# A change to a kernel

A Trainium2 kernel in raw Bass for eight cores. Each change is traced through the code before it is run; then its result is given, and at the end why.

## The inputs

From the reference program:

~~~python
kernel_name = 'mk_prb_d1_jaxref_1024_67583b'
def setup_inputs(seed: int = 0):
    np.random.seed(seed)
    _w = jnp.asarray
    def _L0_attn_setup():
        import jax, jax.numpy as jnp
        import numpy as np
        B, S, D = (4, 4096, 1024)
        key = jax.random.key(seed)
        ks = jax.random.split(key, 7)
        scale = 1.0 / np.sqrt(D)
        return {'x': jax.random.normal(ks[0], (B, S, D), dtype=jnp.float32), 'Wk': jax.random.normal(ks[1], (D, D), dtype=jnp.float32) * scale, 'bk': jax.random.normal(ks[2], (D,), dtype=jnp.float32) * scale, 'Wv': jax.random.normal(ks[3], (D, D), dtype=jnp.float32) * scale, 'bv': jax.random.normal(ks[4], (D,), dtype=jnp.float32) * scale, 'Wq': jax.random.normal(ks[5], (D, D), dtype=jnp.float32) * scale, 'bq': jax.random.normal(ks[6], (D,), dtype=jnp.float32) * scale}
    _L0_attn_in = _L0_attn_setup()
    def _L0_ffn_setup():
        import jax, jax.numpy as jnp
        import numpy as np
        import math
        D_IN = 1024
        FEATURES = (4096, 4096, 1024)
        BATCH, SEQ = (8, 2048)
        def _conn_dense(kernel_bool, x):
            w = jnp.where(kernel_bool, jnp.float32(1.0), jnp.float32(-1.0))
            return x @ w
        key = jax.random.key(seed)
        kx, kk0, kk1, kk2 = jax.random.split(key, 4)
        x = jax.random.normal(kx, (BATCH, SEQ, D_IN), dtype=jnp.float32)
        k0 = jax.random.randint(kk0, (2 * D_IN, FEATURES[0]), 0, 2).astype(jnp.bool_)
        k1 = jax.random.randint(kk1, (FEATURES[0], FEATURES[1]), 0, 2).astype(jnp.bool_)
        k2 = jax.random.randint(kk2, (FEATURES[1], FEATURES[2]), 0, 2).astype(jnp.bool_)
        s0 = jnp.asarray(1.0 / math.sqrt(2 * D_IN), dtype=jnp.float32)
        s1 = jnp.asarray(1.0 / math.sqrt(FEATURES[0]), dtype=jnp.float32)
        s2 = jnp.asarray(1.0 / math.sqrt(FEATURES[1]), dtype=jnp.float32)
        return {'x': x, 'k0': k0, 'k1': k1, 'k2': k2, 's0': s0, 's1': s1, 's2': s2}
    _L0_ffn_in = _L0_ffn_setup()
    _d = {
        "L0_attn_x": _L0_attn_in["x"],
        "L0_attn_Wk": _L0_attn_in["Wk"],
        "L0_attn_bk": _L0_attn_in["bk"],
        "L0_attn_Wv": _L0_attn_in["Wv"],
        "L0_attn_bv": _L0_attn_in["bv"],
        "L0_attn_Wq": _L0_attn_in["Wq"],
        "L0_attn_bq": _L0_attn_in["bq"],
        "L0_ffn_k0": _L0_ffn_in["k0"],
        "L0_ffn_k1": _L0_ffn_in["k1"],
        "L0_ffn_k2": _L0_ffn_in["k2"],
        "L0_ffn_s0": _L0_ffn_in["s0"],
        "L0_ffn_s1": _L0_ffn_in["s1"],
        "L0_ffn_s2": _L0_ffn_in["s2"],
    }
    _x0 = _d["L0_attn_x"]
    _d["L0_attn_x"] = jax.random.normal(jax.random.fold_in(jax.random.key(seed), 1), (4, 8192, 1024), dtype=_x0.dtype)
    del _x0
    return _d
~~~

## The kernel

This version passes the check below. Parts that the changes do not touch are left out, as marked.

~~~python
import math
import numpy as np
import ml_dtypes
from contextlib import ExitStack
import concourse.bass as bass
import concourse.mybir as mybir
from concourse.bass_utils import run_bass_kernel_spmd
from concourse.alu_op_type import AluOpType as OP
F32 = mybir.dt.float32
BF16 = mybir.dt.bfloat16
U8 = mybir.dt.uint8
U16 = mybir.dt.uint16
F16 = mybir.dt.float16
F8 = mybir.dt.float8e4
AF = mybir.ActivationFunctionType
BF = ml_dtypes.bfloat16
D = 1024
NB = 512
NMB = 4
NDK = 8
TST = 512
NTC = 4
NST = 8
TC = NST * TST
# ... lines 25 to 28 left out
PROJ = ("kR", "kI", "vR", "vI", "qR", "qI")
N_LN = 2 * NST
def ln_own(t):
    return t + NST
X_WIDE = (NST + 1) * NTC
def x_slot(c):
    return c % 10 if c < X_WIDE else (c - X_WIDE) % 6
def x_before(c):
    same = [e for e in range(c) if x_slot(e) == x_slot(c)]
    return len(same), same[-1] if same else None
N_FOLD = 12
W_BUF = (0, 1, 2, 3, 4, 0, 1, 2, 3, 4, 2, 3)
def w_before(n):
    same = [m for m in range(n) if W_BUF[m] == W_BUF[n]]
    return len(same), same[-1] if same else None
CH_BCOL = 32
CH_BROW = 33
CH_SCOL = 53
CH_CARRY = 54
CH_OWN = 55
CH_END = CH_OWN + 24 * NST
def ch_fold(n):
    return 4 * n + (5 if n >= 8 else 0)
def ch_own(t, i):
    return CH_OWN + 24 * t + i
def cols(mb, ri):
    at = mb // 2 * 512 + ri * 256 + mb % 2 * 128
    return slice(at, at + 128)
GRAM_A = ((0, 0, 512, 0, 0), (0, 512, 1024, 0, 512),
          (1, 128, 640, 1, 0), (1, 640, 1024, 1, 512), (7, 896, 1024, 1, 896),
          (2, 256, 768, 3, 0), (2, 768, 1024, 3, 512), (6, 768, 1024, 3, 768))
GRAM_B = ((4, 512, 1024, 2, 0), (3, 384, 896, 2, 512))
GRAM_C = ((3, 896, 1024, 0, 0), (5, 640, 1024, 0, 128))
LOWER = (((7, 0, 0), (6, 1, 0), (2, 1, 768)), ((5, 0, 0), (3, 0, 640), (4, 1, 0), (1, 1, 512)))
GSCALE = 2.0 ** -8
ORDER = ("P1", "P2", "P6", "P5", "P7", "P4", "P3")
BANK = {"P1": 0, "P6": 0, "P7": 0, "P4": 0, "P2": 1, "P5": 2, "P3": 2}
OPENS = ("P1", "P2", "P5")
LAYERS = [(0, 0), (1, 0)]
# ... lines 68 to 70 left out
PAIRS = (4, 4, 1)
CHUNKS = (28, 56, 14)
# ... lines 73 to 79 left out
N_STEP, N_QUAD, N_CHUNK = _s, _q, _c
RING = 6
C1 = 2.0 ** -8
def step_of(layer, t, pair, prod, q):
    return STEP0[(layer, t)] + 14 * pair + 2 * ORDER.index(prod) + q
def layer_end(layer, t):
    return STEP0[(layer, t)] + 14 * PAIRS[layer]
def c21_before(quad):
    n = [0, 0]
    for lay in LAYERS:
        k = min(max(quad - QUAD0[lay], 0), 2 * PAIRS[lay[0]])
        n[lay[0] == 2] += k
    return n
PROD_AT = {"P1": 0, "P2": 1, "P4": 2, "P7": 3, "P5": 4, "P3": 5, "P6": 6}
def chunk_used(n):
    lay = max((x for x in LAYERS if CHUNK0[x] <= n), key=lambda x: CHUNK0[x])
    i = n - CHUNK0[lay]
    if lay[0] == 0:
        return STEP0[lay] + 2 * i + 2
    if lay[0] == 1:
        return STEP0[lay] + i + 1
    return STEP0[lay] + 2 * (i // 2) + 2
UNITS = ([(0, mh, m) for mh in range(4) for m in range(2)]
# ... lines 103 to 105 left out
N_TERN, FIRST_UNITS = 8, 6
# ... lines 107 to 112 left out
SUM_SPOTS = {p: _u + i for i, p in enumerate(_places[:-1])}
SPOTS = {p: _u + i for i, p in enumerate(_places[1:])}
assert _u + len(SPOTS) == len(UNITS)
TERN = (0, 0, 0, 1, 0, 1, 0, 1)
TERN_BEFORE = [max((x for x in range(u) if TERN[x] == TERN[u]), default=-1) for u in range(N_TERN)]
LATE = ((), (0,), (1,), (2, 3))
def host_consts():
    e = np.arange(512)[:, None].astype(np.float64)
    trig = np.zeros((2, 512, 512))
    G = np.zeros((NMB, 2, 128, 512))
    c = 1.0 / (D * np.sqrt(D))
    for eo in range(2):
# ... lines 125 to 136 left out
def build_nc():
    nc = bass.Bass("TRN2", target_bir_lowering=False)
    x_own = nc.dram_tensor("x_own", [TC, D], F32, kind="ExternalInput")
    x_extra = nc.dram_tensor("x_extra", [TC, D], F32, kind="ExternalInput")
    Wmat = nc.dram_tensor("Wmat", [N_FOLD, 128, NDK * 256], F32, kind="ExternalInput")
    bvec = nc.dram_tensor("bvec", [128, 3 * NDK], F32, kind="ExternalInput")
    kraw = nc.dram_tensor("kraw", [HALF0[-1], 128, 4 * 1024], U8, kind="ExternalInput")
    s0r = nc.dram_tensor("s0r", [128, 1], F32, kind="ExternalInput")
    s1r = nc.dram_tensor("s1r", [128, 1], F32, kind="ExternalInput")
    s2r = nc.dram_tensor("s2r", [128, 1], F32, kind="ExternalInput")
    maskr = nc.dram_tensor("maskr", [128, 1], F32, kind="ExternalInput")
    trigm = nc.dram_tensor("trigm", [D, 512], BF16, kind="ExternalInput")
    Gm = nc.dram_tensor("Gm", [D, 512], BF16, kind="ExternalInput")
    identm = nc.dram_tensor("identm", [128, 128], BF16, kind="ExternalInput")
    xn_dram = nc.dram_tensor("xn_dram", [TC, D], F16, kind="Internal")
    xnt_dram = nc.dram_tensor("xnt_dram", [NST, 128, NDK * TST], F16, kind="Internal")
    partial_dram = nc.dram_tensor("partial_dram", [TC, D], BF16, kind="Internal")
    w0c = nc.dram_tensor("w0c", [4, 7, 128, 2 * 4 * 256], F8, kind="Internal")
    w1c = nc.dram_tensor("w1c", [8, 7, 128, 16 * 256], F8, kind="Internal")
    w2c = nc.dram_tensor("w2c", [7, 2, 128, 8 * 512], F8, kind="Internal")
    out = nc.dram_tensor("out", [TC, D], F32, kind="ExternalOutput")
    es = ExitStack()
    def sem(name):
        return es.enter_context(nc.semaphore(name))
    def sb(name, shape, dt):
        return es.enter_context(nc.sbuf_tensor(name, shape, dt))
# ... lines 163 to 172 left out
    s_xnt = [sem(f"s_xnt{i}") for i in range(2)]
# ... lines 174 to 180 left out
    s_mm = sem("s_mm")
# ... lines 182 to 184 left out
    s_red = sem("s_red")
    s_ifft = sem("s_ifft")
    s_step = sem("s_step")
    s_ev = sem("s_ev")
# ... lines 189 to 192 left out
    s_xn = sem("s_xn")
# ... lines 194 to 202 left out
    s_dve = sem("s_dve")
# ... lines 204 to 209 left out
    s_prod = sem("s_prod")
    s_xav = sem("s_xav")
# ... lines 212 to 224 left out
    one_t = sb("one_t", [128, 2], BF16)
# ... lines 226 to 230 left out
    bcol = sb("bcol", [128, 24], F32)
    scol = sb("scol", [128, NDK], F16)
    red = sb("red", [128, 12], F32)
# ... lines 234 to 240 left out
    pd = [es.enter_context(nc.psum_tensor(f"pd{i}", [128, 1024], F32))
          for i in range(4)]
    singles = [pd[2][:, 0:512], pd[2][:, 512:1024], pd[3][:, 0:512], pd[3][:, 512:1024]]
    banks = [[pd[i][:, q * 512:(q + 1) * 512] for q in range(2)] for i in range(3)]
    block = es.enter_context(nc.Block())
    def layout(part, *specs):
        made, pos = {}, 0
        with ExitStack() as stack:
            for at, name, shape, dt, size in specs:
                if at * 1024 > pos:
                    stack.enter_context(nc.sbuf_tensor(f"gap_{part}_{at}", [128, at * 1024 - pos], U8))
                made[name] = stack.enter_context(nc.sbuf_tensor(name, shape, dt))
                pos = (at + size) * 1024
        return made
# ... lines 255 to 263 left out
    lb = layout("b",
                (32, "gram", [128, NDK * D], F16, 16),
                *[(48 + 4 * i, f"prod{i}", [128, 2 * D], BF16, 4) for i in range(2)],
                *[(56 + 2 * i, f"xav{i}", [128, D], BF16, 2) for i in range(2)],
                (80, "brow_k", [1, D], BF16, 2), (82, "brow_v", [1, D], BF16, 2),
                (84, "srow", [1, D], F16, 2), (86, "t16", [1, 512], BF16, 1),
                (192, "xn_t0", [128, NTC * D], F16, 8),
                (200, "xsum", [128, D], F32, 4), (204, "xsum_h", [128, D], F16, 2))
    lc = layout("c",
# ... lines 273 to 304 left out
    wsd, wtmp, trig, xn_x = [la["wsd0"], la["wsd1"]], [la["wtmp0"], la["wtmp1"]], la["trig"], la["xn_x"]
    wtmp += [lw["wtmp2"], lw["wtmp3"], lw["wtmp4"]]
    sA = {p: la["A" + p] for p in "kvq"}
    xn_f = [la["xn_f0"], lc["xn_f1"]]
    raw_t = [lc["raw0"], lc["raw1"]]
    gram, prod, xav = lb["gram"], [lb["prod0"], lb["prod1"]], [lb["xav0"], lb["xav1"]]
    brow, srow, t16 = {"k": lb["brow_k"], "v": lb["brow_v"]}, lb["srow"], lb["t16"]
    z_t = [lc["z0"], lc["z1"]]
    u_t, y_t, kv_t = ([lc[f"{n}{i}"] for i in range(2)] for n in ("u", "y", "kv"))
    proj = [lc[f"proj{i}"] for i in range(NMB)]
# ... lines 315 to 326 left out
    def own_block(t):
        return xn_t if t else lb["xn_t0"]
    def layer_scale(layer):
        return (s_scales[:, 8:9], s_scales[:, 4:5], 1.0)[layer]
    def gram_done(eng):
        eng.wait_ge(s_gram, 7)
    def load_x(eng, c):
        L, j = c // NTC, c % NTC
        src, t = (x_extra, L) if L < NST else (x_own, L - NST)
        row = t * TST + j * 128
        if x_before(c)[0]:
            eng.wait_ge(s_xn, x_before(c)[1] + 1)
        if X_WIDE <= c < X_WIDE + 6:
            eng.wait_ge(s_wsd, 1 + max(n for n in range(N_FOLD) if W_BUF[n] == 2 + x_slot(c) // 2))
        eng.dma_start(xring[x_slot(c)][:], src.ap()[row:row + 128, :]).then_inc(s_xc[x_slot(c)], 16)
    def units_stored(eng, upto):
        for i in range(2):
            eng.wait_ge(s_po[i], 16 * ((upto + 1 - i) // 2))
            eng.wait_ge(s_ps[i], 16 * ((upto + 1 - i) // 2))
    @block.sync
    def _(sync):
        def write_own(t):
            sync.wait_ge(s_xn, 4 * (ln_own(t) + 1))
            sync.dma_start(
                xn_dram.ap()[t * TST:(t + 1) * TST, :].rearrange("(j p) d -> p j d", p=128),
                own_block(t)[:]).then_inc(s_xnw, 16)
        def transpose_own(t):
            sync.wait_ge(s_xnw, 16 * (t + 1))
            if t >= 2:
                sync.wait_ge(s_mm, ch_own(t - 2, 23) + 1)
                sync.wait_ge(s_xts[t % 2], 16 * (t // 2))
            elif t == 1:
                sync.wait_ge(s_wsd, 7)
            for dk in range(NDK):
                sync.dma_start(
                    xn_f[t % 2][:, dk * TST:(dk + 1) * TST],
                    xn_dram.ap()[t * TST:(t + 1) * TST, dk * 128:(dk + 1) * 128],
                    transpose=True).then_inc(s_xnt[t % 2], 16)
        def store_transposed(t):
            sync.wait_ge(s_xnt[t % 2], 16 * 8 * (t // 2 + 1))
            sync.dma_start(xnt_dram.ap()[t], xn_f[t % 2][:]).then_inc(s_xts[t % 2], 16)
        def load_w(n):
            if w_before(n)[0]:
                sync.wait_ge(s_wsd, w_before(n)[1] + 1)
            elif W_BUF[n] >= 2:
                sync.wait_ge(s_xn, X_WIDE if W_BUF[n] > 2 else NST * NTC)
            sync.dma_start(wtmp[W_BUF[n]][:], Wmat.ap()[n]).then_inc(s_w[W_BUF[n]], 16)
        for c in range(24):
            load_x(sync, c)
        sync.dma_start(trig[:], trigm.ap().rearrange("(k p) m -> p k m", p=128)).then_inc(s_const, 16)
        sync.dma_start(ident_t[:], identm.ap()).then_inc(s_const, 16)
        sync.dma_start(braw[:], bvec.ap()).then_inc(s_bias, 16)
# ... lines 379 to 430 left out
    def _(te):
        def free_bank(n):
            if n >= 4:
                te.wait_ge(s_ev, n - 3)
            return singles[n % 4]
        def gram_blocks(group, tb):
            xb = xn_x[:, tb * D:(tb + 1) * D]
            for g, (i, lo, hi, pair, at) in enumerate(group):
                mm = te.matmul(pd[pair][:, at:at + hi - lo], xb[:, i * 128:(i + 1) * 128], xb[:, lo:hi],
                               start=(tb == 0 and at % 512 == 0), stop=(tb == 31), skip_group_check=True)
                if tb == 31 and (g + 1 == len(group) or group[g + 1][3] != pair):
                    mm.then_inc(s_gram, 1)
        for tb in range(32):
            te.wait_ge(s_xn, tb + 1)
# ... lines 445 to 450 left out
        def fold(n):
            te.wait_ge(s_wsd, n + 1)
            ch = ch_fold(n)
            for dm in range(2):
                for eo in range(2):
                    bank = free_bank(ch)
                    for ek in range(4):
                        at = eo * 1024 + ek * 256 + dm * 128
                        mm = te.matmul(bank, wsd[n % 2][:, at:at + 128],
                                       trig[:, (eo * 4 + ek) * 512:(eo * 4 + ek + 1) * 512],
                                       start=(ek == 0), stop=(ek == 3))
                    mm.then_inc(s_mm, 1)
                    ch += 1
        bk = bsd[:].rearrange("p (e b k) -> p e b k", e=2, b=3)
        def bias_columns():
            te.wait_ge(s_bsd, 1)
            bank = free_bank(CH_BCOL)
            for mb in range(NMB):
                for ri in range(2):
                    for ek in range(4):
                        eo = mb // 2
                        cs = cols(mb, ri)
                        at = eo * 2048 + ek * 512 - eo * 512
                        c = 3 * (2 * mb + ri)
                        mm = te.matmul(bank[:, c:c + 3], trig[:, at + cs.start:at + cs.stop], bk[:, eo, :, ek],
                                       start=(mb + ri + ek == 0), stop=(ek == 3), skip_group_check=True)
            mm.then_inc(s_mm, 1)
        def bias_rows():
            for b in range(2):
                for eo in range(2):
                    n = CH_BROW + 2 * b + eo
                    bank = free_bank(n)
                    for ek in range(4):
                        at = eo * 2048 + ek * 512
                        mm = te.matmul(bank[0:1, :], bk[:, eo, b, ek:ek + 1], trig[:, at:at + 512],
                                       start=(ek == 0), stop=(ek == 3))
                    mm.then_inc(s_mm, 1)
        def token_sums():
            te.wait_ge(s_xsh, 1)
            te.wait_ge(s_gv, 2)
            for h in range(2):
                at = pd[0][0:1, 512:1024] if h == 0 else pd[1][0:1, 0:512]
                te.matmul(at, one_t[:, 0:1], xsum_h[:, h * 512:(h + 1) * 512],
                          start=True, stop=True).then_inc(s_gram, 1)
        def lower_rows(rnd):
            for x in range(2):
                for j, pair, at in LOWER[rnd]:
                    if pair == x:
                        for i in range(j):
                            mm = te.matmul(pd[pair][:, at + i * 128: at + (i + 1) * 128],
                                           gram[:, i * D + j * 128: i * D + (j + 1) * 128],
                                           ident_t[:], start=True, stop=True)
                mm.then_inc(s_low, 1)
        te.wait_ge(s_const, 16 * 2)
        te.wait_ge(s_ga, 4)
# ... lines 506 to 509 left out
        for n in range(4, 8):
            fold(n)
        bias_columns()
        bias_rows()
        te.wait_ge(s_gv, 5)
        te.wait_ge(s_srow, 2)
        lower_rows(0)
# ... lines 517 to 523 left out
        bank = free_bank(CH_SCOL)
        for j in range(NDK):
            mm = te.matmul(bank[:, j:j + 1], srow[0:1, j * 128:(j + 1) * 128], one_t[0:1, 0:1],
                           start=True, stop=True)
        mm.then_inc(s_mm, 1)
        def project(t, i):
            p, ri = PROJ[i % 6]
            cs = cols(i // 6, "RI".index(ri))
            bank = free_bank(ch_own(t, i))
            for dk in range(NDK):
                mm = te.matmul(bank, sA[p][:, dk * D + cs.start: dk * D + cs.stop],
                               xn_f[t % 2][:, dk * TST:(dk + 1) * TST], start=(dk == 0), stop=(dk == NDK - 1))
            mm.then_inc(s_mm, 1)
        def carry_sums():
            acc = free_bank(CH_CARRY)
            def reduce(i):
                te.wait_ge(s_prod, i + 1)
                rows = slice(0, 128 if i < NDK else 1)
                for mb in range(NMB):
                    for ri in range(2):
                        cs = cols(mb, ri)
                        te.matmul(acc[:, 4 * ri + mb:4 * ri + mb + 1], prod[i % 2][rows, cs], one_t[rows, 0:1],
                                  start=(i + mb + ri == 0), stop=(i == NDK), skip_group_check=True)
                        mm = te.matmul(acc[:, 8 + mb:9 + mb], prod[i % 2][rows, D + cs.start:D + cs.stop],
                                       one_t[rows, 0:1], start=False, stop=(i == NDK and ri == 1),
                                       skip_group_check=True)
                mm.then_inc(s_red if i < NDK else s_mm, 1)
            te.wait_ge(s_la, 3)
            te.wait_ge(s_lv, 4)
            for i in range(NDK + 1):
                if i >= 2:
                    te.wait_ge(s_xav, i - 1)
                rows = slice(0, 128 if i < NDK else 1)
                for eo in range(2):
                    o = pd[i % 2][rows, eo * 512:(eo + 1) * 512]
                    for j in range(NDK):
                        w = gram[:, j * D + i * 128: j * D + (i + 1) * 128] if i < NDK else scol[:, j:j + 1]
                        te.matmul(o, w, sA["v"][:, j * D + eo * 512: j * D + (eo + 1) * 512],
                                  start=(j == 0), stop=False)
                    w = srow[0:1, i * 128:(i + 1) * 128] if i < NDK else t16[0:1, 0:1]
                    mm = te.matmul(o, w, brow["v"][0:1, eo * 512:(eo + 1) * 512], start=False, stop=True)
                mm.then_inc(s_q, 1)
                if i >= 1:
                    reduce(i - 1)
            reduce(NDK)
        def inverse(t, tci):
            q = 4 * t + tci
            te.wait_ge(s_z, NMB * (t + 1))
            if t == NST - 1:
                pair = pd[3]
                te.wait_ge(s_sq, q)
            else:
                pair = pd[q % 2]
                if q >= 2:
                    te.wait_ge(s_sq, q - 1)
            for eo in range(2):
                for x in range(4):
                    mb, ri = 2 * eo + x // 2, x % 2
                    at = mb * D + ri * 512 + tci * 128
                    mm = te.matmul(pair[:, eo * 512:(eo + 1) * 512], z_t[t % 2][:, at:at + 128],
                                   sG[:, (2 * mb + ri) * 512:(2 * mb + ri + 1) * 512],
                                   start=(x == 0), stop=(x == 3))
            mm.then_inc(s_ifft, 1)
        carry_sums()
        te.wait_ge(s_sg, 16)
        for t in range(NST):
            te.wait_ge(s_xnt[t % 2], 16 * 8 * (t // 2 + 1))
            for i in range(24):
                project(t, i)
                if t >= 1 and i in (17, 21):
                    for tci in range(2):
                        inverse(t - 1, tci + (2 if i == 21 else 0))
        for layer, t in LAYERS:
# ... lines 597 to 602 left out
            for pair in range(PAIRS[layer]):
                for ip, prod_ in enumerate(ORDER):
                    for q in range(2):
# ... lines 606 to 609 left out
                        elif quad < 2 and prod_ == "P5":
                            te.wait_ge(s_ev, CH_END)
                        elif prod_ == "P1":
                            na, nvv = c21_before(quad - 1)
# ... lines 614 to 640 left out
                        else:
# ... lines 642 to 645 left out
                            for mi in range(2):
                                for kt in range(nk):
# ... lines 648 to 656 left out
                                    mm = te.matmul(
# ... lines 658 to 660 left out
                                        skip_group_check=True)
                        mm.then_inc(s_step, 1)
                if (layer, t) == (0, 0):
                    for tci in LATE[pair]:
                        inverse(NST - 1, tci)
    @block.scalar
    def _(sc):
        na = 0
        def own(inst):
            nonlocal na
            inst.then_inc(s_act, 1)
            na += 1
        def normalize(L):
            b = L % 2
            sc.wait_ge(s_var, L + 1)
            own(sc.activation(var[b][:], var[b][:], AF.Ln, bias=cst_t[:, 0:1]))
            sc.wait_ge(s_act, na)
            own(sc.activation(rstd[b][:], var[b][:], AF.Exp, scale=cst_t[:, 1:2]))
            sc.wait_ge(s_act, na)
            for j in range(NTC):
                own(sc.activation(shift[b][:, j:j + 1], nmean[b][:, j:j + 1], AF.Copy,
                                  scale=rstd[b][:, j:j + 1]))
            sc.wait_ge(s_act, na)
            if L < NST:
                dst = xn_x[:, L * NTC * D:(L + 1) * NTC * D]
            else:
                t = L - NST
                dst = own_block(t)[:]
                if t == 1:
                    gram_done(sc)
                elif t >= 2:
                    sc.wait_ge(s_xnw, 16 * t)
            for j in range(NTC):
                c = NTC * L + j
                sc.activation(dst[:, j * D:(j + 1) * D], xring[x_slot(c)][:], AF.Identity,
                              scale=rstd[b][:, j:j + 1], bias=shift[b][:, j:j + 1]).then_inc(s_xn, 1)
                if c >= X_WIDE + 1 and c + 5 < NTC * N_LN:
                    load_x(sc, c + 5)
        def evict(n, dst, src, **kw):
            sc.wait_ge(s_mm, n + 1)
            sc.activation(dst, src, AF.Identity if kw else AF.Copy, **kw).then_inc(s_ev, 1)
        def convert(dst, src, scale, bias):
            at = 10 + (-4, -3, -1, 1).index(bias)
            return sc.activation(dst, src, AF.Identity, scale=scale, bias=s_scales[:, at:at + 1], saturate=False)
        def prepare_quarters(u):
            sc.wait_ge(s_tern, u + 1)
            if u >= 2:
                sc.wait_ge(s_po[u % 2], 16 * (u // 2))
            t = tern[TERN[u]]
            convert(w8q[u % 2][:, 0:2048], t[:, 0:2048], 1.0, -1)
            convert(w8q[u % 2][:, 2048:3072], t[:, 2048:3072], -1.0, 1).then_inc(s_pa0, 1)
        def prepare(u):
            scale = 2.0 if UNITS[u][0] else 1.0
            sc.wait_ge(s_pd, u + 1)
            if u >= 2:
                sc.wait_ge(s_ps[u % 2], 16 * (u // 2))
            convert(w8s[u % 2][:, 0:3072], sums[u % 2][:, 0:3072], scale, -4)
            convert(w8s[u % 2][:, 3072:4096], sums[u % 2][:, 3072:4096], scale, -3).then_inc(s_pa, 1)
        def gram_rows(done, i, lo, hi, pair, at):
            sc.wait_ge(s_gram, done)
            sc.activation(gram[:, i * D + lo:i * D + hi], pd[pair][:, at:at + hi - lo], AF.Copy,
                          scale=GSCALE).then_inc(s_ga, 1)
        def lower_row(rnd, j, at):
            sc.wait_ge(s_low, 2 * rnd + 1)
            sc.copy(gram[:, j * D:j * D + j * 128], pd[0][:, at:at + j * 128]).then_inc(s_la, 1)
        def evict_fold(n):
            for i in range(4):
                dm, eo = 2 * (n % 4) + i // 2, i % 2
                at = dm * D + eo * 512
                ch = ch_fold(n) + i
                evict(ch, sA["kvq"[n // 4]][:, at:at + 512], singles[ch % 4])
# ... lines 732 to 739 left out
        sc.wait_ge(s_xs, 32)
        sc.copy(xsum_h[:], xsum[:]).then_inc(s_xsh, 1)
        for n in range(4):
            evict_fold(n)
        for h, bank in enumerate((pd[0][0:1, 512:1024], pd[1][0:1, 0:512])):
            sc.wait_ge(s_gram, 6 + h)
            sc.activation(srow[0:1, h * 512:(h + 1) * 512], bank, AF.Copy, scale=GSCALE).then_inc(s_srow, 1)
        for n in range(4, 8):
            evict_fold(n)
        evict(CH_BCOL, bcol[:], singles[CH_BCOL % 4][:, 0:24])
        gram_done(sc)
        for b, p in enumerate("kv"):
            for eo in range(2):
                n = CH_BROW + 2 * b + eo
                evict(n, brow[p][0:1, eo * 512:(eo + 1) * 512], singles[n % 4][0:1, :])
        lower_row(0, 7, 0)
        evict_fold(8)
        evict_fold(9)
# ... lines 758 to 761 left out
        evict_fold(11)
        evict(CH_SCOL, scol[:], singles[CH_SCOL % 4][:, 0:NDK])
        prepare(0)
        for i in range(NDK + 1):
            sc.wait_ge(s_q, i + 1)
            if i >= 2:
                sc.wait_ge(s_prod, i - 1)
            rows = slice(0, 128 if i < NDK else 1)
            sc.copy(xav[i % 2][rows, :], pd[i % 2][rows, :]).then_inc(s_xav, 1)
            if i in (1, 4):
                prepare_quarters(1 + i // 4)
            if i in (2, 5):
                prepare(1 + i // 4)
            if i == 7:
                normalize(ln_own(1))
        evict(CH_CARRY, red[:], singles[CH_CARRY % 4][:, 0:12])
        def evict_proj(t, i):
            mb, pr = i // 6, i % 6
            if t >= 1 and pr == 0:
                sc.wait_ge(s_z, NMB * (t - 1) + mb + 1)
            c = 3 * (2 * mb + pr % 2) + pr // 2
            n = ch_own(t, i)
            evict(n, proj[mb][:, pr * 512:(pr + 1) * 512], singles[n % 4], bias=bcol[:, c:c + 1], scale=1.0)
        def evict_inverse(t, tci):
            q = 4 * t + tci
            pair = pd[3] if t == NST - 1 else pd[q % 2]
            sc.wait_ge(s_ifft, q + 1)
            if q >= 4:
                sc.wait_ge(s_pw[q % 4], 16 * (q // 4))
            sc.copy(eo_t[q % 4][:], pair[:, :]).then_inc(s_eo, 1)
            if q >= 1:
                sc.wait_ge(s_sq, q)
            sc.activation(squares[:], pair[:, :], AF.Square, accum_out=S_t[:, q:q + 1]).then_inc(s_sq, 1)
        for i in range(24):
            evict_proj(0, i)
            if i in (1, 6, 13):
                prepare_quarters(3 + i // 6)
            if i in (3, 9, 16):
                prepare(3 + i // 8)
# ... lines 801 to 850 left out
    def _(v):
        nv = 0
        def own(inst):
            nonlocal nv
            inst.then_inc(s_dve, 1)
            nv += 1
            return nv
# ... lines 858 to 860 left out
        v.wait_ge(s_dve, nv)
        v.memset(red[:], 0.0).then_inc(s_init, 1)
        def statistics(L):
            b = L % 2
            for j in range(NTC):
                c = NTC * L + j
                v.wait_ge(s_xc[x_slot(c)], 16 * (x_before(c)[0] + 1))
                for h in range(2):
                    own(v.bn_stats(stats[b][:, (2 * j + h) * 6:(2 * j + h + 1) * 6],
                                   xring[x_slot(c)][:, h * 512:(h + 1) * 512]))
            v.wait_ge(s_dve, nv)
            for j in range(NTC):
                own(v.bn_aggr(mv[b][:, 2 * j:2 * j + 2], stats[b][:, 12 * j:12 * (j + 1)]))
            v.wait_ge(s_dve, nv)
            if L >= 2:
                v.wait_ge(s_xn, NTC * (L - 1))
            pairs = mv[b][:].rearrange("p (j r) -> p r j", r=2)
            own(v.tensor_scalar(nmean[b][:], pairs[:, 0], -1.0, None, op0=OP.mult))
            v.wait_ge(s_dve, nv)
            v.tensor_copy(var[b][:], pairs[:, 1]).then_inc(s_var, 1)
        def halves(n):
            w, o = wtmp[W_BUF[n]], wsd[n % 2]
            v.wait_ge(s_w[W_BUF[n]], 16 * (w_before(n)[0] + 1))
            if n >= 2:
                v.wait_ge(s_mm, ch_fold(n - 2) + 4)
            own(v.tensor_add(o[:, 0:1024], w[:, 0:1024], w[:, 1024:2048]))
            v.wait_ge(s_dve, nv)
            v.tensor_sub(o[:, 1024:2048], w[:, 0:1024], w[:, 1024:2048]).then_inc(s_wsd, 1)
        def prepare(u):
            layer, h, i = UNITS[u][0], HALF0[u], u % 2
            if layer == 0:
                for x in (h, h + 1):
                    v.wait_ge(s_pl[x % 2], 16 * (x // 2 + 1))
                if TERN_BEFORE[u] >= 0:
                    v.wait_ge(s_pa0, TERN_BEFORE[u] + 1)
                    v.wait_ge(s_pd, TERN_BEFORE[u] + 1)
                src = tern[TERN[u]][:].bitcast(U16)
                v.scalar_tensor_tensor(src, raw_t[0][:].bitcast(U16), 257.0,
                                       raw_t[1][:].bitcast(U16), op0=OP.add, op1=OP.subtract).then_inc(s_tern, 1)
                v.wait_ge(s_tern, u + 1)
            else:
                v.wait_ge(s_pl[h % 2], 16 * (h // 2 + 1))
                src = raw_t[h % 2][:].bitcast(U16)
                q = w8q[i][:].bitcast(U16)
                v.wait_ge(s_po[i], 16 * (u // 2))
                own(v.tensor_scalar(q[:, 0:1024], src[:, 0:1024], -128.0, float(0xB8B8), op0=OP.mult, op1=OP.add))
                v.wait_ge(s_dve, nv)
                v.tensor_scalar(q[:, 1024:1536], src[:, 1024:1536], 128.0, float(0x3838),
                                op0=OP.mult, op1=OP.add).then_inc(s_pq, 1)
            f = 1.0 if layer else 2.0
            a11, a12, a22, a21 = (src[:, x * 512:(x + 1) * 512] for x in range(4))
            o7, o1, o4, o2 = (sums[i][:].bitcast(U16)[:, x * 512:(x + 1) * 512] for x in range(4))
            if u == 0:
                v.wait_ge(s_xnw, 16)
            if u >= 2:
                v.wait_ge(s_pa, u - 1)
            own(v.scalar_tensor_tensor(o1, a21, f * 0x0101, a22, op0=OP.add, op1=OP.add))
            own(v.scalar_tensor_tensor(o7, a11, f * 0x0202, a21, op0=OP.add, op1=OP.subtract))
            v.wait_ge(s_dve, nv)
            own(v.tensor_sub(o2, o1, a11))
            v.wait_ge(s_dve, nv)
            v.scalar_tensor_tensor(o4, a12, f * 0x0303, o2, op0=OP.add, op1=OP.subtract).then_inc(s_pd, 1)
        def gram_rows(done, i, lo, hi, pair, at):
            v.wait_ge(s_gram, done)
            v.tensor_scalar(gram[:, i * D + lo:i * D + hi], pd[pair][:, at:at + hi - lo], GSCALE, None,
                            op0=OP.mult).then_inc(s_gv, 1)
        def lower_row(rnd, j, at):
            v.wait_ge(s_low, 2 * rnd + 2)
            v.tensor_copy(gram[:, j * D:j * D + j * 128], pd[1][:, at:at + j * 128]).then_inc(s_lv, 1)
        for L in range(NST):
            statistics(L)
# ... lines 932 to 940 left out
        for i, at in ((0, 8), (1, 7)):
# ... lines 942 to 946 left out
        for at in (7, 8):
# ... lines 948 to 967 left out
        halves(10)
        halves(11)
        gram_done(v)
        own(v.memset(t16[:], TC * GSCALE))
        prepare(0)
        lower_row(1, 4, 0)
        lower_row(1, 1, 512)
        def products(i):
            rows = slice(0, 128 if i < NDK else 1)
            a = sA["k"][:, i * D:(i + 1) * D] if i < NDK else brow["k"][0:1, :]
            o = prod[i % 2]
            v.wait_ge(s_xav, i + 1)
            if i >= 2:
                v.wait_ge(s_red, i - 1)
            a4 = a.rearrange("p (e h c) -> p e h c", e=2, h=2)
            q4 = xav[i % 2][rows, :].rearrange("p (e h c) -> p e h c", e=2, h=2)
            o4 = o[rows, D:2 * D].rearrange("p (e h c) -> p e h c", e=2, h=2)
            own(v.tensor_mul(o[rows, 0:D], a, xav[i % 2][rows, :]))
            own(v.tensor_mul(o4[:, :, 0], a4[:, :, 1], q4[:, :, 0]))
            v.wait_ge(s_dve, nv)
            v.tensor_mul(o4[:, :, 1], a4[:, :, 0], q4[:, :, 1]).then_inc(s_prod, 1)
        for i in range(NDK + 1):
            products(i)
            if i in (0, 3):
                prepare(1 + i // 3)
            if i == 5:
                statistics(ln_own(1))
        v.wait_ge(s_ev, CH_CARRY + 1)
        own(v.tensor_copy(carry[:, 4:8], red[:, 4:8]))
        v.wait_ge(s_dve, nv)
        own(v.tensor_sub(red[:, 4:8], red[:, 0:4], red[:, 4:8]))
        own(v.tensor_copy(red[0:1, 8:9], carry[0:1, 4:5]))
# ... lines 1000 to 1005 left out
        REAL, IMAG = slice(0, 512), slice(512, 1024)
        ROW0 = slice(0, 1)
        def elementwise(t, mb):
            k, kv, q = (proj[mb][:, i * D:(i + 1) * D] for i in range(3))
            x = mb % 2
            u, y, w = u_t[x], y_t[x], kv_t[x]
            z = z_t[t % 2][:, mb * D:(mb + 1) * D]
            v.wait_ge(s_ev, ch_own(t, 6 * mb + 5) + 1)
            v.wait_ge(s_dve, nv)
            own(v.tensor_mul(u[:], k, kv))
            own(v.tensor_mul(y[:, REAL], k[:, REAL], kv[:, IMAG]))
            own(v.tensor_mul(y[:, IMAG], k[:, IMAG], kv[:, REAL]))
            v.wait_ge(s_dve, nv)
            if mb == 0:
                own(v.tensor_copy(y[ROW0, REAL], u[ROW0, IMAG]))
                own(v.memset(y[ROW0, IMAG], 0.0))
                v.wait_ge(s_dve, nv)
                own(v.memset(u[ROW0, IMAG], 0.0))
                v.wait_ge(s_dve, nv)
            for h, (x, op, part) in enumerate(((u, OP.subtract, REAL), (y, OP.add, IMAG))):
                own(v.tensor_tensor_scan(w[:, part], x[:, REAL], x[:, IMAG],
                                         carry[:, 2 * mb + h:2 * mb + h + 1], op0=OP.add, op1=op))
            v.wait_ge(s_dve, nv)
            own(v.tensor_copy(carry[:, 2 * mb:2 * mb + 2], w[:].rearrange("p (r c) -> p c r", r=2)[:, 511]))
            a1 = own(v.tensor_mul(u[:], w[:], q))
            own(v.tensor_mul(y[:, REAL], w[:, IMAG], q[:, REAL]))
            a3 = own(v.tensor_mul(y[:, IMAG], w[:, REAL], q[:, IMAG]))
            if t >= 2:
                v.wait_ge(s_ifft, 4 * (t - 1))
            v.wait_ge(s_dve, a1)
            own(v.tensor_add(z[:, REAL], u[:, REAL], u[:, IMAG]))
            v.wait_ge(s_dve, a3)
            zs = v.tensor_sub(z[:, IMAG], y[:, REAL], y[:, IMAG])
            if mb == 0:
                own(zs)
                v.wait_ge(s_dve, nv)
                zs = v.tensor_copy(z[ROW0, :], u[ROW0, :])
            zs.then_inc(s_z, 1)
# ... lines 1044 to 1053 left out
            own(v.tensor_sub(o["P7"], o["P6"], x4[:, 0, 0]))
            v.wait_ge(s_dve, nv)
            v.tensor_sub(o["P4"], o["P6"], x4[:, 1, 0]).then_inc(s_xnc, 1)
        prepare(3)
        prepare(4)
        elementwise(0, 0)
        prepare(5)
# ... lines 1061 to 1087 left out
        for layer, t in LAYERS:
# ... lines 1089 to 1112 left out
            for pair in range(PAIRS[layer]):
                quads = [QUAD0[(layer, t)] + 2 * pair + q for q in range(2)]
                if layer == 2:
                    cs = s_scales[:, 15:16]
                    v.wait_ge(s_dve, nv)
                    for name, si, bk, prod_, done, xi, part in (
# ... lines 1119 to 1128 left out
                        for q in range(2):
                            o = xa[xi + q][:, part]
                            v.wait_ge(s_step, step_of(layer, t, pair, prod_, q) + 1)
                            v.scalar_tensor_tensor(o, banks[bk][q], cs, o, op0=OP.mult,
                                                   op1=OP.add).then_inc(done, 1)
                    continue
                r = r0 if layer == 0 else r1
# ... lines 1136 to 1168 left out
        def sum_tokens(e):
            for tb in range(4 * e, 4 * e + 4):
                g.wait_ge(s_xn, tb + 1)
                xb = xn_x[:, tb * D:(tb + 1) * D]
                if tb == 0:
                    g.tensor_copy(xsum[:], xb).then_inc(s_xs, 1)
                else:
                    g.wait_ge(s_xs, tb)
                    g.tensor_tensor(xsum[:], xsum[:], xb, op=OP.add).then_inc(s_xs, 1)
        for e in range(NST):
            sum_tokens(e)
        def load_raw(u):
            if u == 0:
                g.wait_ge(s_wsd, 7)
            elif u < N_TERN + 2:
                g.wait_ge(s_tern, min(u, N_TERN))
            else:
                g.wait_ge(s_pd, u - 1)
            for h in range(HALF0[u], HALF0[u + 1]):
                g.dma_start(raw_t[h % 2][:], kraw.ap()[h]).then_inc(s_pl[h % 2], 16)
# ... lines 1189 to 1204 left out
        def store_inverse(t, tci):
            q = 4 * t + tci
            g.wait_ge(s_eo, q + 1)
            g.dma_start(partial_dram.ap()[q * 128:(q + 1) * 128, :], eo_t[q % 4][:]).then_inc(s_pw[q % 4], 16)
# ... lines 1209 to 1227 left out
        def load_tile(t):
            for i in range(4):
                rows = slice(t * TST + i * 128, t * TST + (i + 1) * 128)
                if t >= 1:
                    g.wait_ge(s_ow[i], 16 * t)
                g.dma_start(xa[i][:], x_own.ap()[rows, :]).then_inc(s_bx[i], 16)
                g.dma_start(part_b[i][:], partial_dram.ap()[rows, :]).then_inc(s_pr[i], 16)
# ... lines 1235 to 1262 left out
def kernel(L0_attn_x, L0_attn_Wk, L0_attn_bk, L0_attn_Wv, L0_attn_bv,
# ... lines 1264 to 1266 left out
    B, S, _ = x.shape
    trig, G = host_consts()
# ... lines 1269 to 1280 left out
        np.asarray(b, np.float32).reshape(NDK, 128).T for b in (L0_attn_bk, L0_attn_bv, L0_attn_bq)], axis=1))
    def rep(v):
        return np.ascontiguousarray(
            np.broadcast_to(np.asarray(v, np.float32).reshape(1, 1), (128, 1)))
# ... lines 1285 to 1308 left out
~~~

## The check

Each version is built for the chip and then run in the instruction-level simulator with its race detector on. The run must end, and the outputs must be finite and agree with the reference within bounds. A version can fail by a data race, a semaphore race, a deadlock, NaN or inf, wrong values, a read of memory that it has not written, or a refusal by the build. The simulator fills memory that was never written with NaN and refuses most reads of bytes that still belong to an earlier tile.

## Change 1, to the kernel above

~~~diff
--- before.py
+++ after.py
@@ -42,15 +42,15 @@
     same = [m for m in range(n) if W_BUF[m] == W_BUF[n]]
     return len(same), same[-1] if same else None
 CH_BCOL = 32
-CH_BROW = 33
-CH_SCOL = 53
-CH_CARRY = 54
-CH_OWN = 55
+CH_SCOL = 49
+CH_SVEC = 50
+CH_CARRY = 53
+CH_OWN = 52
 CH_END = CH_OWN + 24 * NST
 def ch_fold(n):
-    return 4 * n + (5 if n >= 8 else 0)
+    return 4 * n + (1 if n >= 8 else 0)
 def ch_own(t, i):
-    return CH_OWN + 24 * t + i
+    return CH_OWN + 24 * t + i - (1 if (t, i) in ((0, 0), (0, 1)) else 0)
 def cols(mb, ri):
     at = mb // 2 * 512 + ri * 256 + mb % 2 * 128
     return slice(at, at + 128)
@@ -265,8 +265,8 @@
                 (32, "gram", [128, NDK * D], F16, 16),
                 *[(48 + 4 * i, f"prod{i}", [128, 2 * D], BF16, 4) for i in range(2)],
                 *[(56 + 2 * i, f"xav{i}", [128, D], BF16, 2) for i in range(2)],
-                (80, "brow_k", [1, D], BF16, 2), (82, "brow_v", [1, D], BF16, 2),
-                (84, "srow", [1, D], F16, 2), (86, "t16", [1, 512], BF16, 1),
+                (80, "svec", [128, 16], F32, 1), (81, "bias_t", [128, 24], F32, 1),
+                (82, "bias_c", [128, 12], F32, 1), (84, "srow", [1, D], F16, 2),
                 (192, "xn_t0", [128, NTC * D], F16, 8),
                 (200, "xsum", [128, D], F32, 4), (204, "xsum_h", [128, D], F16, 2))
     lc = layout("c",
@@ -308,7 +308,7 @@
     xn_f = [la["xn_f0"], lc["xn_f1"]]
     raw_t = [lc["raw0"], lc["raw1"]]
     gram, prod, xav = lb["gram"], [lb["prod0"], lb["prod1"]], [lb["xav0"], lb["xav1"]]
-    brow, srow, t16 = {"k": lb["brow_k"], "v": lb["brow_v"]}, lb["srow"], lb["t16"]
+    srow, svec, bias_t, bias_c = (lb[x] for x in ("srow", "svec", "bias_t", "bias_c"))
     z_t = [lc["z0"], lc["z1"]]
     u_t, y_t, kv_t = ([lc[f"{n}{i}"] for i in range(2)] for n in ("u", "y", "kv"))
     proj = [lc[f"proj{i}"] for i in range(NMB)]
@@ -475,16 +475,6 @@
                         mm = te.matmul(bank[:, c:c + 3], trig[:, at + cs.start:at + cs.stop], bk[:, eo, :, ek],
                                        start=(mb + ri + ek == 0), stop=(ek == 3), skip_group_check=True)
             mm.then_inc(s_mm, 1)
-        def bias_rows():
-            for b in range(2):
-                for eo in range(2):
-                    n = CH_BROW + 2 * b + eo
-                    bank = free_bank(n)
-                    for ek in range(4):
-                        at = eo * 2048 + ek * 512
-                        mm = te.matmul(bank[0:1, :], bk[:, eo, b, ek:ek + 1], trig[:, at:at + 512],
-                                       start=(ek == 0), stop=(ek == 3))
-                    mm.then_inc(s_mm, 1)
         def token_sums():
             te.wait_ge(s_xsh, 1)
             te.wait_ge(s_gv, 2)
@@ -510,7 +500,6 @@
         for n in range(4, 8):
             fold(n)
         bias_columns()
-        bias_rows()
         te.wait_ge(s_gv, 5)
         te.wait_ge(s_srow, 2)
         lower_rows(0)
@@ -535,37 +524,49 @@
                                xn_f[t % 2][:, dk * TST:(dk + 1) * TST], start=(dk == 0), stop=(dk == NDK - 1))
             mm.then_inc(s_mm, 1)
         def carry_sums():
-            acc = free_bank(CH_CARRY)
             def reduce(i):
                 te.wait_ge(s_prod, i + 1)
-                rows = slice(0, 128 if i < NDK else 1)
+                acc = free_bank(CH_CARRY)
                 for mb in range(NMB):
                     for ri in range(2):
                         cs = cols(mb, ri)
-                        te.matmul(acc[:, 4 * ri + mb:4 * ri + mb + 1], prod[i % 2][rows, cs], one_t[rows, 0:1],
-                                  start=(i + mb + ri == 0), stop=(i == NDK), skip_group_check=True)
-                        mm = te.matmul(acc[:, 8 + mb:9 + mb], prod[i % 2][rows, D + cs.start:D + cs.stop],
-                                       one_t[rows, 0:1], start=False, stop=(i == NDK and ri == 1),
+                        te.matmul(acc[:, 4 * ri + mb:4 * ri + mb + 1], prod[i % 2][:, cs], one_t[:, 0:1],
+                                  start=(i + mb + ri == 0), stop=(i == NDK - 1), skip_group_check=True)
+                        mm = te.matmul(acc[:, 8 + mb:9 + mb], prod[i % 2][:, D + cs.start:D + cs.stop],
+                                       one_t[:, 0:1], start=False, stop=(i == NDK - 1 and ri == 1),
                                        skip_group_check=True)
-                mm.then_inc(s_red if i < NDK else s_mm, 1)
+                mm.then_inc(s_red if i < NDK - 1 else s_mm, 1)
             te.wait_ge(s_la, 3)
             te.wait_ge(s_lv, 4)
-            for i in range(NDK + 1):
+            for i in range(NDK):
                 if i >= 2:
                     te.wait_ge(s_xav, i - 1)
-                rows = slice(0, 128 if i < NDK else 1)
                 for eo in range(2):
-                    o = pd[i % 2][rows, eo * 512:(eo + 1) * 512]
+                    o = pd[i % 2][:, eo * 512:(eo + 1) * 512]
                     for j in range(NDK):
-                        w = gram[:, j * D + i * 128: j * D + (i + 1) * 128] if i < NDK else scol[:, j:j + 1]
-                        te.matmul(o, w, sA["v"][:, j * D + eo * 512: j * D + (eo + 1) * 512],
-                                  start=(j == 0), stop=False)
-                    w = srow[0:1, i * 128:(i + 1) * 128] if i < NDK else t16[0:1, 0:1]
-                    mm = te.matmul(o, w, brow["v"][0:1, eo * 512:(eo + 1) * 512], start=False, stop=True)
+                        mm = te.matmul(o, gram[:, j * D + i * 128: j * D + (i + 1) * 128],
+                                       sA["v"][:, j * D + eo * 512: j * D + (eo + 1) * 512],
+                                       start=(j == 0), stop=(j == NDK - 1))
                 mm.then_inc(s_q, 1)
                 if i >= 1:
                     reduce(i - 1)
-            reduce(NDK)
+                if i == 1:
+                    bank = free_bank(CH_SVEC)
+                    te.wait_ge(s_ev, CH_SCOL + 1)
+                    for b in range(2):
+                        for mb in range(NMB):
+                            for ri in range(2):
+                                cs, c = cols(mb, ri), 8 * b + 4 * ri + mb
+                                for j in range(NDK):
+                                    mm = te.matmul(bank[:, c:c + 1],
+                                                   sA["kv"[b]][:, j * D + cs.start: j * D + cs.stop],
+                                                   scol[:, j:j + 1], start=(b + mb + ri + j == 0),
+                                                   stop=(j == NDK - 1), skip_group_check=True)
+                    mm.then_inc(s_mm, 1)
+            te.wait_ge(s_xnt[0], 16 * 8)
+            for i in range(2):
+                project(0, i)
+            reduce(NDK - 1)
         def inverse(t, tci):
             q = 4 * t + tci
             te.wait_ge(s_z, NMB * (t + 1))
@@ -588,7 +589,7 @@
         te.wait_ge(s_sg, 16)
         for t in range(NST):
             te.wait_ge(s_xnt[t % 2], 16 * 8 * (t // 2 + 1))
-            for i in range(24):
+            for i in range(0 if t else 2, 24):
                 project(t, i)
                 if t >= 1 and i in (17, 21):
                     for tci in range(2):
@@ -748,10 +749,6 @@
             evict_fold(n)
         evict(CH_BCOL, bcol[:], singles[CH_BCOL % 4][:, 0:24])
         gram_done(sc)
-        for b, p in enumerate("kv"):
-            for eo in range(2):
-                n = CH_BROW + 2 * b + eo
-                evict(n, brow[p][0:1, eo * 512:(eo + 1) * 512], singles[n % 4][0:1, :])
         lower_row(0, 7, 0)
         evict_fold(8)
         evict_fold(9)
@@ -762,19 +759,19 @@
         evict_fold(11)
         evict(CH_SCOL, scol[:], singles[CH_SCOL % 4][:, 0:NDK])
         prepare(0)
-        for i in range(NDK + 1):
+        for i in range(NDK):
+            if i == 2:
+                evict(CH_SVEC, svec[:], singles[CH_SVEC % 4][:, 0:16])
             sc.wait_ge(s_q, i + 1)
             if i >= 2:
                 sc.wait_ge(s_prod, i - 1)
-            rows = slice(0, 128 if i < NDK else 1)
-            sc.copy(xav[i % 2][rows, :], pd[i % 2][rows, :]).then_inc(s_xav, 1)
+            sc.copy(xav[i % 2][:], pd[i % 2][:, :]).then_inc(s_xav, 1)
             if i in (1, 4):
                 prepare_quarters(1 + i // 4)
             if i in (2, 5):
                 prepare(1 + i // 4)
-            if i == 7:
+            if i == 6:
                 normalize(ln_own(1))
-        evict(CH_CARRY, red[:], singles[CH_CARRY % 4][:, 0:12])
         def evict_proj(t, i):
             mb, pr = i // 6, i % 6
             if t >= 1 and pr == 0:
@@ -792,9 +789,13 @@
             if q >= 1:
                 sc.wait_ge(s_sq, q)
             sc.activation(squares[:], pair[:, :], AF.Square, accum_out=S_t[:, q:q + 1]).then_inc(s_sq, 1)
-        for i in range(24):
+        sc.wait_ge(s_prod, NDK - 1)
+        for i in range(2):
             evict_proj(0, i)
-            if i in (1, 6, 13):
+        evict(CH_CARRY, red[:], singles[CH_CARRY % 4][:, 0:12])
+        for i in range(2, 24):
+            evict_proj(0, i)
+            if i in (2, 6, 13):
                 prepare_quarters(3 + i // 6)
             if i in (3, 9, 16):
                 prepare(3 + i // 8)
@@ -968,31 +969,54 @@
         halves(10)
         halves(11)
         gram_done(v)
-        own(v.memset(t16[:], TC * GSCALE))
         prepare(0)
         lower_row(1, 4, 0)
         lower_row(1, 1, 512)
         def products(i):
-            rows = slice(0, 128 if i < NDK else 1)
-            a = sA["k"][:, i * D:(i + 1) * D] if i < NDK else brow["k"][0:1, :]
+            a = sA["k"][:, i * D:(i + 1) * D]
             o = prod[i % 2]
             v.wait_ge(s_xav, i + 1)
             if i >= 2:
                 v.wait_ge(s_red, i - 1)
             a4 = a.rearrange("p (e h c) -> p e h c", e=2, h=2)
-            q4 = xav[i % 2][rows, :].rearrange("p (e h c) -> p e h c", e=2, h=2)
-            o4 = o[rows, D:2 * D].rearrange("p (e h c) -> p e h c", e=2, h=2)
-            own(v.tensor_mul(o[rows, 0:D], a, xav[i % 2][rows, :]))
+            q4 = xav[i % 2][:].rearrange("p (e h c) -> p e h c", e=2, h=2)
+            o4 = o[:, D:2 * D].rearrange("p (e h c) -> p e h c", e=2, h=2)
+            own(v.tensor_mul(o[:, 0:D], a, xav[i % 2][:]))
             own(v.tensor_mul(o4[:, :, 0], a4[:, :, 1], q4[:, :, 0]))
             v.wait_ge(s_dve, nv)
             v.tensor_mul(o4[:, :, 1], a4[:, :, 0], q4[:, :, 1]).then_inc(s_prod, 1)
-        for i in range(NDK + 1):
+        def bias_part():
+            v.wait_ge(s_ev, CH_SVEC + 1)
+            bc = bcol[:].rearrange("p (m r b) -> p b r m", m=NMB, r=2)
+            sk, sv = (svec[:, 8 * b:8 * b + 8].rearrange("p (r m) -> p r m", r=2) for b in range(2))
+            tv, x, y = (bias_t[:, 8 * i:8 * i + 8].rearrange("p (r m) -> p r m", r=2) for i in range(3))
+            own(v.scalar_tensor_tensor(tv, bc[:, 1], TC * GSCALE, sv, op0=OP.mult, op1=OP.add))
+            own(v.tensor_mul(y, sk, bc[:, 1]))
+            v.wait_ge(s_dve, nv)
+            own(v.tensor_mul(x, bc[:, 0], tv))
+            v.wait_ge(s_dve, nv)
+            own(v.tensor_add(bias_c[:, 0:8], bias_t[:, 8:16], bias_t[:, 16:24]))
+            v.wait_ge(s_dve, nv)
+            for r in range(2):
+                own(v.tensor_mul(x[:, r], bc[:, 0, 1 - r], tv[:, r]))
+                own(v.tensor_mul(y[:, r], sk[:, 1 - r], bc[:, 1, r]))
+            v.wait_ge(s_dve, nv)
+            own(v.tensor_add(x, x, y))
+            v.wait_ge(s_dve, nv)
+            own(v.tensor_add(bias_c[:, 8:12], x[:, 0], x[:, 1]))
+        for i in range(NDK):
             products(i)
             if i in (0, 3):
                 prepare(1 + i // 3)
+            if i == 2:
+                bias_part()
             if i == 5:
                 statistics(ln_own(1))
+        prepare(3)
         v.wait_ge(s_ev, CH_CARRY + 1)
+        v.wait_ge(s_dve, nv)
+        own(v.tensor_add(red[:], red[:], bias_c[:]))
+        v.wait_ge(s_dve, nv)
         own(v.tensor_copy(carry[:, 4:8], red[:, 4:8]))
         v.wait_ge(s_dve, nv)
         own(v.tensor_sub(red[:, 4:8], red[:, 0:4], red[:, 4:8]))
@@ -1054,7 +1078,6 @@
             own(v.tensor_sub(o["P7"], o["P6"], x4[:, 0, 0]))
             v.wait_ge(s_dve, nv)
             v.tensor_sub(o["P4"], o["P6"], x4[:, 1, 0]).then_inc(s_xnc, 1)
-        prepare(3)
         prepare(4)
         elementwise(0, 0)
         prepare(5)
~~~

### Trace

**Step 1. Hunks in order.**
- Channel constants: `CH_BROW` goes; `CH_SCOL` 49, `CH_SVEC` 50, `CH_CARRY` 53, `CH_OWN` 52; `ch_fold` and `ch_own` change, hence banks `singles[n % 4]` and the `s_mm`/`s_ev` values.
- Layout b: `brow_k`, `brow_v`, `t16` go; `svec` (80 KiB), `bias_t` (81), `bias_c` (82) come.
- TensorE: `bias_rows` goes; `reduce` covers 8 trips; an SVEC group is added at `i == 1`; `project(0, 0)` and `project(0, 1)` move before `reduce(7)`.
- ScalarE: the bias row evictions go; SVEC is evicted at `i == 2`; `normalize(ln_own(1))` moves to i = 6; two projection evictions precede CARRY; `prepare_quarters(3)` moves from i = 1 to 2.
- VectorE: the `t16` memset goes; `bias_part` is added; `prepare(3)` moves before the CARRY wait; `red` gains `bias_c`.

**Step 2. Channel numbers.** Folds 0..7 use 0..31, BCOL 32, folds 8..11 use 33..48, SCOL 49, SVEC 50. `ch_own(0,0)` = 51, `ch_own(0,1)` = 52, CARRY 53, `ch_own(0,2)` = 54. The last, `ch_own(7,23)`, is 243, and `CH_END` = 244. No number is missing or doubled.

TensorE increments `s_mm` in the order SCOL (50), SVEC (51), the two projections (52, 53), `reduce(7)` (54). ScalarE evicts SVEC, projections 0 and 1, CARRY, then projection 2. Both orders match the numbers, so each threshold means its own channel.

**Step 3. PSUM banks.** SCOL uses single 1, SVEC 2, projection 0 single 3, projection 1 single 0, CARRY 1, projection 2 single 2. Is CARRY opened over an unread SCOL? `free_bank(53)` waits for `s_ev` >= 50, after SCOL's eviction. SVEC waits for 47 and then 50. Projection 0 waits for 48, projection 1 for 49, projection 2 for 51, which is SVEC's eviction. The CARRY group stays open in single 1 from `reduce(0)` to `reduce(7)`; nothing else uses single 1 in that span.

Its start flag appears once. The Trainium skill's PSUM page says that such a start clears the whole bank's bits and that later matmuls overwrite clear columns and add to set ones. Distinct columns under one start are therefore right for both CARRY and SVEC.

**Step 4. Operands of SVEC and the early projections.** `scol` is written by ScalarE; `te.wait_ge(s_ev, CH_SCOL + 1)` closes that and covers every `sA` eviction, since channel 48 is earlier. In trip 0 `sA["v"]` is read before that wait, but `free_bank(49)` has waited for 46, past channel 31. The early projections read k and `xn_f[0]`; `te.wait_ge(s_xnt[0], 16 * 8)` is new and closes the latter. The DMA queue order lies in omitted lines, but `prepare(0)` on VectorE already waits for the first `s_xnw`, before any product.

**Step 5. The trips.**
- i = 0: `pd[0]` gives `s_q` 1, xav 1, `products(0)`, `s_prod` 1.
- i = 1: `pd[1]`, `reduce(0)` (`s_red` 1), then SVEC. ScalarE copies xav[1], runs `prepare_quarters(1)`, which needs `s_tern` 2 from VectorE's `prepare(1)` after `products(0)`, then waits for `s_mm` 51. TensorE needs only `s_prod` 1 for that.
- i = 2: TensorE needs `s_xav` 1. ScalarE has evicted SVEC before xav[0] is rewritten. `products(2)` needs `s_red` 1, and `bias_part` needs `s_ev` 51, already met.
- i = 7: `products(7)` needs `s_red` 6. TensorE does `reduce(6)`, the projections, then `reduce(7)` with `s_prod` 8.

`s_red` reaches 7, and no printed wait asks for more. ScalarE waits for `s_prod` 7, evicts 51 and 52, and gets CARRY at `s_mm` 54. VectorE reaches `s_prod` 8 before `prepare(3)`. No cycle shows.

**Step 6. Moved `normalize` and `prepare(3)`.** `statistics(ln_own(1))` follows `products(5)`; `normalize` follows xav 6, so `s_var` is met without needing xav 7. `prepare(3)` needs raw loads gated by `s_tern` 3 (`prepare(2)`, at i = 3) and `s_pa` 2 (ScalarE at i = 2). ScalarE's later `prepare_quarters(3)` needs `s_tern` 4, which VectorE supplies without waiting for CARRY.

Does the earlier write to `tern[1]` strike live bytes? At that point VectorE has finished all products, and `s_q` 8 has retired the gram matmuls; only `reduce(7)`'s read of `prod[1]` can be open. The address of `tern[1]` is omitted, so an overlap with `prod[1]` cannot be tested here. `xn_t`'s address for the earlier `normalize` is also unseen.

**Step 7. Early eviction into `proj[0]`.** Only its first 1024 columns are written before CARRY. `proj`'s place is omitted. By `s_mm` 52 TensorE has finished gram and `reduce(6)`; `sc.wait_ge(s_prod, NDK - 1)` retires `products(6)`, the last user of xav[0]. Thus gram, prod[0] and xav[0] are dead. prod[1] and xav[1] would not be, and nothing printed places `proj[0]` on them.

**Step 8. New tiles.** `svec` is written whole, 16 columns, before VectorE reads it at `s_ev` 51. `bias_t` columns 0:24 are each written before being read, with `s_dve` waits. `bias_c[:, 0:8]` and `[:, 8:12]` fill all 12. Each tile fits its 1 KiB slot (64, 96, 48 bytes). They take the former brow place, written after `gram_done` on both engines. `bias_c` lives past CARRY, longer than `brow_v` did; its next users in layout c are omitted.

The `x` in-place add follows a wait, and the second writes to `x` and `y` follow the wait after the first sum. Operands are F32 in SBUF at partition 0, legal for VectorE.

**Step 9. Values.** The old extra terms were `srow` times `brow_v`, weighted by Ak, and `scol`·Av plus 16·bv, weighted by bk (TC·GSCALE = 4096/256 = 16). Together they are sk·bv + bk·(sv + 16·bv). `bias_part` forms exactly this: `tv`, `y`, `x`. Is the index order right? `svec` column 8b + 4r + m matches `(r m)`; `bcol` column 3(2m + r) + b matches `(m r b)`. Entries 0:8 pair like parts, and 8:12 sum k[1-r]·v[r], matching `acc` columns 4·ri + mb and 8 + mb. The row 0 repair follows the add, after waits, so it sees the same sums as before. F32 bias terms replace BF16 ones.

**Step 10. Weighing.** Numbering, banks, counts and algebra close. What stays possible is an overlap in the omitted layout for `tern[1]`, `proj[0]` or `xn_t` with the last reads of prod[1]. The riskiest visible access is the early `proj[0]` eviction, closed as far as printed by `sc.wait_ge(s_prod, NDK - 1)` and the `s_mm` wait. The forecast is a pass, with a data race the main alternative.

Verdict before the run: it passes the check (chance of passing: 73 in 100).

### Result

The version failed with a data race.

~~~text
RaceCondition: Single-core race (core 0)
WRITE(xn_t0) without proper synchronization with prior op WRITE(wtmp1) that updates s_w1 to 32, but this WRITE only waited on s_w1 >= 16. The prior op is SDMA packets on HWDGE queue of SP (qSPDynamicHW) engines 0,1,2,3,4,5,6,7,8,9,10,11,12,13,14,15 (#47 on engine 0).
Prior Instruction I-122 :  SP DMACopy out=[dt.float32@wtmp1_set:[[2048, 128], [1, 2048]]] in=[dt.float32@Wmat_set+1572864:[[2048, 128], [1, 2048]]] queue=qSPDynamicHW mode=Copy oob_is_err=True cce_op=AluOpType.bypass single_packet=False ant_dge_precooked=True  update:S[s_w1]+=16
Current Instruction I-27211 : ACT Activation out=[dt.float16@xn_t0_set:[[4096, 128], [1, 1024]]] in=[dt.float32@xring2_set:[[1024, 128], [1, 1024]], dt.float32@shift0_set:[[4, 128], [1, 1]], dt.float32@rstd0_set:[[4, 128], [1, 1]], 0] func=ActivationFunctionType.Identity  update:S[s_xn]++1
~~~

## Trying a fix

The message sets ScalarE's write of `xn_t0`, which waited for `s_w1` >= 16, against the load of `Wmat` block 6 into `wtmp1` (offset 1572864 = 6 x 262144), which raises `s_w1` to 32. The two tiles now share bytes. `layout` sets `pos = (at + size) * 1024` but allocates only the given shape. `svec`, `bias_t` and `bias_c` declare 1 KiB each and hold 64, 96 and 48 bytes per partition, so every later tile of layout b sinks by 3072 - 208 = 2864 bytes, less any padding. `xn_t0` starts below 192 KiB, likely inside `wtmp1`; `srow`, `xsum` and `xsum_h` move too. Step 8's fit inside a slot is not enough: the slot must be filled. The removed rows did fill theirs. A repair must supply the missing bytes, which full-width shapes do without touching the other layouts. A wait would leave the overlap.

~~~diff
--- before.py
+++ after.py
@@ -266,6 +266,6 @@
                 *[(48 + 4 * i, f"prod{i}", [128, 2 * D], BF16, 4) for i in range(2)],
                 *[(56 + 2 * i, f"xav{i}", [128, D], BF16, 2) for i in range(2)],
-                (80, "svec", [128, 16], F32, 1), (81, "bias_t", [128, 24], F32, 1),
-                (82, "bias_c", [128, 12], F32, 1), (84, "srow", [1, D], F16, 2),
+                (80, "svec", [128, 256], F32, 1), (81, "bias_t", [128, 256], F32, 1),
+                (82, "bias_c", [128, 256], F32, 1), (84, "srow", [1, D], F16, 2),
                 (192, "xn_t0", [128, NTC * D], F16, 8),
                 (200, "xsum", [128, D], F32, 4), (204, "xsum_h", [128, D], F16, 2))
@@ -762,5 +762,5 @@
         for i in range(NDK):
             if i == 2:
-                evict(CH_SVEC, svec[:], singles[CH_SVEC % 4][:, 0:16])
+                evict(CH_SVEC, svec[:, 0:16], singles[CH_SVEC % 4][:, 0:16])
             sc.wait_ge(s_q, i + 1)
             if i >= 2:
@@ -1016,5 +1016,5 @@
         v.wait_ge(s_ev, CH_CARRY + 1)
         v.wait_ge(s_dve, nv)
-        own(v.tensor_add(red[:], red[:], bias_c[:]))
+        own(v.tensor_add(red[:], red[:], bias_c[:, 0:12]))
         v.wait_ge(s_dve, nv)
         own(v.tensor_copy(carry[:, 4:8], red[:, 4:8]))
~~~

256 F32 columns are exactly 1024 bytes, so `srow` returns to 84 KiB, `xn_t0` to 192, `xsum` to 200 and `xsum_h` to 204, their places in the passing version. The two whole-tile uses are narrowed to the 16 and 12 columns that carry data; the rest is never read. No count changes. What remains is a second fault behind the first: `proj[0]`, `tern[1]` or another unprinted tile of layout c may meet `prod[1]` or `bias_c` while live. A pass is more likely. Chance of passing: 80 in 100.

The patched version passed the check.

The run confirms that filling the three slots ends the reported race, and that no second fault shows in the check; the patched version was not run on a chip. It does not show which shape or slice is needed alone, and the place of `wtmp1` stays a guess at left-out lines. The patch cures the fault: it adds no wait and keeps the whole change, at the price of unused columns. Another place to mend is the gap computation in `layout`.

## Why change 1 failed

The rule that decides the case is in `layout`: a tile's address is the sum of what was really allocated before it, while the gaps are computed from declared sizes. The two agree only while each tile fills its declared size, or its shortfall is made up by hand. It comes from the code, and the passing run bears it out. Before the change, the later tiles kept their places only because every tile before them, the removed rows among them, filled its declared size exactly; no printed line tests this.

A chip would be exposed too: the bytes really overlap, and the Trainium skill's architecture page calls unsynchronised concurrent access a real hazard.

The trace in hindsight. Step 8 went wrong: "Each tile fits its 1 KiB slot (64, 96, 48 bytes)." It treated the first number of each layout entry as an absolute address and asked only whether a tile was too large. Step 1's listing of `bias_t` at 81 and `bias_c` at 82 reads the declared numbers the same way. Running the printed loop on the new row would have shown no gap before `bias_t`, although `svec` ends far short of 81 KiB.

The printed entries `srow`, `xn_t0`, `xsum` and `xsum_h` follow the changed row, yet no step asked whether they moved. Steps 6, 7 and 10 looked for overlaps among tiles whose access moved in time, not among tiles whose address moved. Steps 2 to 5 and the algebra of step 9 hold on recount. The alternative named in step 10 has the right kind but the wrong place: reads of `prod[1]` play no part.

Step 6 also errs in saying that only `reduce(7)`'s read of `prod[1]` can be open at `prepare(3)`: `products(7)` waits only for `s_red` 6, so `reduce(6)`'s read of `prod[0]` and the early projections may be open too. That slip did not cause the failure, and the patched version passed with `prepare(3)` left where it was.

To carry over. When a change swaps tiles in a hand-packed layout, run the allocator loop with actual bytes. If it advances by a declared size, a tile smaller than declared moves every later tile of that layout down, where it can overlap tiles of another layout.
